# A change to a kernel

A Trainium2 kernel in raw Bass for eight cores. Each change is traced through the code before it is run; then its result is given, and at the end why.

## The inputs

From the reference program:

~~~python
kernel_name = 'mk_conv_preact_d2_conv_nchw512_ab1c07'
_drawn_inputs = setup_inputs
def setup_inputs(seed: int = 0):
    np.random.seed(seed)
    _w = jnp.asarray
    def _rec_inputs():
        import jax
        import jax.numpy as jnp
        _gk = jax.random.key(seed)
        x = -0.0002928 + 1 * jax.random.normal(jax.random.fold_in(_gk, 1), (8, 512, 32, 32), jnp.float32)
        return x
    x = _rec_inputs()
    def _L0_conv_setup():
        import jax, jax.numpy as jnp
        import numpy as np
        DIM = 512
        NUM_HEADS = 8
        KEY_DIM = 64
        VALUE_DIM = 64
        key = jax.random.key(seed)
        k1, k2, k3, k4, k5 = jax.random.split(key, 5)
        s = DIM ** (-0.5)
        x = jax.random.normal(k1, (8, DIM, 32, 32), dtype=jnp.float32)
        query_proj = jax.random.normal(k2, (NUM_HEADS, KEY_DIM, DIM), dtype=jnp.float32) * s
        key_proj = jax.random.normal(k3, (DIM, KEY_DIM), dtype=jnp.float32) * s
        value_proj = jax.random.normal(k4, (DIM, VALUE_DIM), dtype=jnp.float32) * s
        out_proj = jax.random.normal(k5, (DIM, NUM_HEADS, VALUE_DIM), dtype=jnp.float32) * s
        return {'x': x, 'query_proj': query_proj, 'key_proj': key_proj, 'value_proj': value_proj, 'out_proj': out_proj}
    _L0_conv_all = _L0_conv_setup()
    _L0_conv_in = {k: v for k, v in _L0_conv_all.items() if k in ('query_proj', 'key_proj', 'value_proj', 'out_proj', )}
    del _L0_conv_all
    def _L1_conv_setup():
        import jax, jax.numpy as jnp
        import numpy as np
        key = jax.random.key(seed)
        k1, k2, k3, k4, k5 = jax.random.split(key, 5)
        B, Cin, H, W = (64, 512, 28, 28)
        Cout, Rout, Rin, KH, KW = (512, 128, 128, 3, 3)
        scale = 0.05
        return {'x': jax.random.normal(k1, (B, Cin, H, W), dtype=jnp.float32), 'first_factor': jax.random.normal(k2, (Rin, Cin), dtype=jnp.float32) * scale, 'core_tensor': jax.random.normal(k3, (Rout, Rin, KH, KW), dtype=jnp.float32) * scale, 'last_factor': jax.random.normal(k4, (Cout, Rout), dtype=jnp.float32) * scale, 'bias': jax.random.normal(k5, (Cout,), dtype=jnp.float32) * scale}
    _L1_conv_all = _L1_conv_setup()
    _L1_conv_in = {k: v for k, v in _L1_conv_all.items() if k in ('first_factor', 'core_tensor', 'last_factor', 'bias', )}
    del _L1_conv_all
    return {
        "x": x,
        "L0_conv_query_proj": _L0_conv_in["query_proj"],
        "L0_conv_key_proj": _L0_conv_in["key_proj"],
        "L0_conv_value_proj": _L0_conv_in["value_proj"],
        "L0_conv_out_proj": _L0_conv_in["out_proj"],
        "L1_conv_first_factor": _L1_conv_in["first_factor"],
        "L1_conv_core_tensor": _L1_conv_in["core_tensor"],
        "L1_conv_last_factor": _L1_conv_in["last_factor"],
        "L1_conv_bias": _L1_conv_in["bias"],
    }
def setup_inputs(seed=0):
    import zlib
    import numpy as np
    out = dict(_drawn_inputs(seed))
    spreads = {}
    factors = {}
    for name, (base, spread) in spreads.items():
        noise = np.random.default_rng([zlib.crc32(name.encode()), seed]).standard_normal(out[name].shape)
        drawn = base * np.exp(spread * noise) if base else spread * noise
        out[name] = jnp.asarray(drawn.astype(out[name].dtype))
    for name, factor in factors.items():
        out[name] = (out[name] * factor).astype(out[name].dtype)
    return out
~~~

## The kernel

This version passes the check below. Parts that the changes do not touch are left out, as marked.

~~~python
from contextlib import ExitStack
import concourse.bass as bass
from concourse import mybir
F32 = mybir.dt.float32
F32R = mybir.dt.float32r
ALU = mybir.AluOpType
ACT = mybir.ActivationFunctionType
AX = mybir.AxisListType
P = 128
HALF = 512
EPS = 1e-5
def build_program(nc, x, kvq_w, query_w, out_w, first_w, core_w, last_w, bias_w, out):
    _, C, HGT, WID = x.shape
    N = HGT * WID
    CT = C // P
    PAIRS = 1 + query_w.shape[1]
# ... lines 17 to 19 left out
    HALVES = N // HALF
    GROUP = C // 32
    KD = 64
    assert HALVES == 2 and WID == 32 and RANK == P and PAIRS * P == C and TAPS == KW * KW
    UNITS = PAIRS * HALVES
# ... lines 25 to 30 left out
    PARTS = 2 * HALVES
# ... lines 32 to 44 left out
    OUT_WEIGHTS_AT = {(2 * p + 6, 0): p for p in range(PAIRS)}
    CORE_WEIGHTS_AT = {(2, 3): 0, (3, 0): 1, (3, 3): 2}
    QUERY_WEIGHTS_SCALED_AT, QUERY_WEIGHTS_HIGH_AT, QUERY_WEIGHTS_LOW_AT = (
        {(0, 2): 1, (1, 0): 2}, {(0, 3): 1, (1, 1): 2}, {(1, 0): 1, (1, 3): 2})
    UNIT_ORDER = [(0, 0), (0, 1)] + [(p, 0) for p in range(1, PAIRS)] + [(p, 1) for p in range(1, PAIRS)]
    LAST_WEIGHTS_AT = (0, 1)
    PIECES = [(0, HALF), (HALF, HALF // 2), (HALF + HALF // 2, HALF // 2)]
    RESULTS = len(PIECES) * CT
    LAST_WITHIN = {(1, 5): 0, (1, 8): 1, (2, 5): 4, (2, 8): 5}
    LAST_AFTER = [(), (2, 3), range(6, RESULTS)]
    ADDED_BY_POOL = (6, 7)
# ... lines 56 to 62 stand in the diff
        def sb(name, shape, dt=F32):
            return ctx.enter_context(nc.sbuf_tensor(name, shape, dt))
        def sem(name):
            return ctx.enter_context(nc.semaphore(name))
        x1 = sb("x1", [P, CT, N])
        xh, xl = sb("xh", [P, CT, N], F32R), sb("xl", [P, CT, N], F32R)
        qa = sb("qa", [P, 2, 2, HALF], F32R)
        qb = sb("qb", [P, 2, 2, HALF], F32R)
        qs = sb("qs", [P, 2, 2, HALF], F32R)
        ka, kb = sb("ka", [P, N], F32R), sb("kb", [P, N], F32R)
        v1, v2 = sb("v1", [P, MT, P], F32R), sb("v2", [P, MT, P], F32R)
# ... lines 74 to 76 left out
        osum = sb("osum", [P, 2, HALF])
        rbc = sb("rbc", [P, 2, HALF])
        onorm = sb("onorm", [P, HALF])
        kvqh, kvql = sb("kvqh", [P, CT, 2 * P], F32R), sb("kvql", [P, CT, 2 * P], F32R)
        wqh, wql = sb("wqh", [P, PAIRS - 1, CT, P], F32R), sb("wql", [P, PAIRS - 1, CT, P], F32R)
# ... lines 82 to 84 left out
        wo_raw = sb("wo_raw", [P, PAIRS, C])
        core_raw = sb("core_raw", [P, TAPS, P])
        ident = sb("ident", [P, P])
        neg_avg, avg_var, avg_all = sb("neg_avg", [P, P]), sb("avg_var", [P, P]), sb("avg_all", [P, P])
        eps_part = sb("eps_part", [P, 2 * PARTS])
        bias_col = sb("bias_col", [P, CT])
        neg_half = sb("neg_half", [P, CT])
        nmax2 = sb("nmax2", [P, QT, 2])
        nmax = sb("nmax", [P, 2, QT], F32R)
        sumt, rect = sb("sumt", [P, 2, QT]), sb("rect", [P, 2, QT])
        wq_raw = wo_raw[:, 0:PAIRS - 1, :].rearrange("p q (t n) -> p q t n", t=CT)
        kvq_raw = rbc[:].rearrange("p a b -> p (a b)").rearrange("p (t n) -> p t n", t=CT)
        last_raw = onorm[:]
# ... lines 98 to 104 stand in the diff
        late_centred, onorm_late = wo_raw[:, 0:CT - 1, :], wo_raw[:, PAIRS - 1, :]
        yh = ph[:].rearrange("p a b -> p (a b)")[:, 0:PADH * PADW].rearrange("p (r w) -> p r w", w=PADW)
        yl = pl[:].rearrange("p a b -> p (a b)")[:, 0:PADH * PADW].rearrange("p (r w) -> p r w", w=PADW)
        zh, zl = oth[:, 0, :], otl[:, 0, :]
        bounce = nc.dram_tensor("bounce", [2, HALF], F32, kind="Internal").ap()
        st = ctx.enter_context(nc.psum_tensor("st", [P, 2, 2, HALF], F32))
        ob = ctx.enter_context(nc.psum_tensor("ob", [P, 2, HALF], F32))
        ring = ctx.enter_context(nc.psum_tensor("ring", [P, 2, HALF], F32))
        st_bank = [st[:, 0, 0, :], st[:, 0, 1, :], st[:, 1, 0, :], st[:, 1, 1, :]]
        kv_bank = st_bank[0:2]
        v_bank = ob[:, 0, :].rearrange("p (m n) -> p m n", n=KD)
        first_max_bank = [st_bank[2], st_bank[3], ob[:, 0, :]]
        sums_bank = ob[:, 0, :].rearrange("p (t n) -> p t n", t=QT)
# ... lines 118 to 127 stand in the diff
                self.batches = [slice(*b) for b in batches]
                self.stats = sb(name + "_stats", [P, CT, PARTS, 3])
                self.dmean, self.spread = (sb(name + n, [P, CT, PARTS]) for n in ("_dm", "_sp"))
                self.neg_mean, self.vsum, self.rstd = (sb(name + n, [P, CT]) for n in ("_gm", "_vs", "_rs"))
                self.stat_done = sem(name + "_stat_done")
                self.mean_made = sem(name + "_mean_made")
                self.mean_kept = sem(name + "_mean_kept")
                self.dev_done = sem(name + "_dev_done")
                self.spread_done = sem(name + "_spread_done")
                self.var_made = sem(name + "_var_made")
                self.vsum_done = sem(name + "_vsum_done")
                self.rstd_done = sem(name + "_rstd_done")
                self.high_done = sem(name + "_high_done")
                self.low_dve = sem(name + "_low_dve")
                self.centred_done = sem(name + "_centred_done")
                self.low_pool = sem(name + "_low_pool")
# ... lines 144 to 147 left out
        n1, n2 = Norm("n1", [(0, 1), (1, 2), (2, 3), (3, 4)]), Norm("n2", [(0, 1), (1, 2), (2, 3), (3, 4)])
        avg_ready = sem("avg_ready")
        wq_scaled, wq_hi, wq_lo = sem("wq_scaled"), sem("wq_hi"), sem("wq_lo")
        wo_hi, wo_lo = sem("wo_hi"), sem("wo_lo")
        core_hi, core_lo = sem("core_hi"), sem("core_lo")
        last_hi, last_lo = sem("last_hi"), sem("last_lo")
        kv_made, k_hi, k_lo, kb_done, kv_kept = (sem(n) for n in ("kv_made", "k_hi", "k_lo", "kb_done", "kv_kept"))
# ... lines 155 to 163 left out
        low_dve, low_pool = sem("low_dve"), sem("low_pool")
# ... lines 165 to 172 left out
        y_made, y_hi, y_lo = sem("y_made"), sem("y_hi"), sem("y_lo")
        z_made, z_hi, z_lo = sem("z_made"), sem("z_hi"), sem("z_lo")
        last_made, last_done = sem("last_made"), sem("last_done")
        last_copied, last_pool = sem("last_copied"), sem("last_pool")
        out_stored = sem("out_stored")
        def ahead_tiles(s, k):
            if s == 0 and k < 2:
                return [(1, n) for n in ((2, 3, 4), (5, 6))[k]]
            if k == 3:
                return [(s + 2, n) for n in (0, 1) if s + 2 < SUBS]
            return [(s + 1, n) for n in ((2, 3), (4, 5, 6), (7,))[k] if s + 1 < SUBS]
# ... lines 184 to 190 stand in the diff
            return (n % QT, n // QT) if s == 0 else (n // 2, n % 2)
        ring_items = [("queries", 0), ("queries", 1), ("max", 1, 0), ("max", 1, 1)]
        for s in range(SUBS + 1):
            for k in range(STEPS):
                ring_items += [("max",) + item for item in ahead_tiles(s, k)]
                for kind, at in (("queries", QUERIES_AT), ("project", PROJECT_AT), ("partial", PARTIAL_AT),
                                 ("mean", MEAN_AT), ("var", VAR_AT)):
                    if (s, k) in at:
                        ring_items.append((kind, at[s, k]))
        place = {item: n for n, item in enumerate(ring_items)}
        counted = [("queries", 0)]
        for item in head:
# ... lines 203 to 217 left out
        def query_weights(pair):
            if pair == 0:
                return kvqh[:, :, P:2 * P], kvql[:, :, P:2 * P]
# ... lines 221 to 223 left out
        def three_pass(pe, bank, hi_lo_pairs, first=True, final=True):
# ... lines 225 to 233 left out
        def late_slot(t, i):
            return t[:, PAIRS - 1, HALF + i * BLK:HALF + (i + 1) * BLK]
# ... lines 236 to 249 left out
        def half(j):
            return slice(j * HALF, (j + 1) * HALF)
        def piece(n):
            return n // HALVES, half(n % HALVES)
        def result(n):
            p, c = n // CT, n % CT
            start, length = PIECES[p]
            return p, c, x1[:, c, start:start + length], last_bank[n % len(last_bank)][:, 0:length]
        def store(engine, n, count):
            c, (start, length) = n % CT, PIECES[n // CT]
            engine.dma_start(out[0, c * P:(c + count) * P].rearrange("(t p) h w -> p t (h w)", p=P)[:, :, start:start + length],
                             x1[:, c:c + count, start:start + length]).then_inc(out_stored, 16)
        block = ctx.enter_context(nc.Block())
# ... lines 263 to 283 stand in the diff
                if s < BROKEN:
                    sp.dma_start(row, nmax[:, s % 2, :].bitcast(F32)).then_inc(max_row, 16)
                else:
                    for a in range(2):
                        sp.dma_start(row[:, a, :], nmax[:, s % 2, 2 * a:2 * a + 2].bitcast(F32)).then_inc(max_row, 16)
            def spread_queries_high(u):
                sp.wait_ge(q_hi, u)
                for a in range(2):
                    src = qs[a * 64:a * 64 + 64, u % 2, 0, :].bitcast(F32)
                    sp.dma_start(qa[0:64, u % 2, a, :].bitcast(F32), src).then_inc(q_spread[a], 16)
                    sp.dma_start(qa[64:128, u % 2, a, :].bitcast(F32), src).then_inc(q_spread[a], 16)
            def spread_queries_low(u):
                sp.wait_ge(q_lo, u)
                for a in range(2):
                    sp.dma_start(qb[0:64, u % 2, a, :].bitcast(F32), qs[a * 64:a * 64 + 64, u % 2, 1, :].bitcast(F32)
                                 ).then_inc(ql_spread, 16)
            max_to_row(0)
# ... lines 301 to 312 stand in the diff
                    spread_queries_low(2)
                if (s - 1, 3) in QUERIES_AT:
                    spread_queries_high(QUERIES_AT[s - 1, 3])
                    spread_queries_low(QUERIES_AT[s - 1, 3])
                if s + 1 < SUBS:
                    max_to_row(s + 1)
                if 1 <= s <= BROKEN:
                    r = (s - 1) % 2
                    sp.wait_ge(o_kept, s)
                    sp.dma_start(sumt[:, r, :], osum[64:65, r, :]).then_inc(sums_turned, 16)
                    sp.wait_ge(rec_done, s)
                    sp.dma_start(bounce[r:r + 1, :].rearrange("o (p c) -> (o p) c", c=QT), rect[:, r, :]
                                 ).then_inc(rec_stored, 16)
                    sp.wait_ge(rec_stored, s * 16)
                    if s == 1:
# ... lines 328 to 333 stand in the diff
            sp.wait_ge(out_stored, (len(STORED_BY_SYNC) + 1) * 16)
            sp.wait_ge(max_row, max_rows(SUBS))
            for a in range(2):
                sp.wait_ge(q_spread[a], (UNITS - 1) * 32)
            sp.wait_ge(ql_spread, (UNITS - 1) * 32)
        @block.gpsimd
        def _(pool):
            pool.memset(v1[:].bitcast(F32), 1.0).then_inc(ones_ready, 1)
            pool.memset(neg_avg[:], -1.0 / (GROUP * PARTS)).then_inc(consts_ready, 1)
            pool.wait_ge(consts_ready, 1)
            blocks = neg_avg[:].rearrange("p (g j) -> p g j", j=GROUP)
# ... lines 345 to 353 left out
            pool.memset(ident[:], 0.0).then_inc(consts_ready, 1)
            pool.wait_ge(consts_ready, 6)
            pool.affine_select(out=ident[:], in_=ident[:], compare_op=ALU.not_equal, fill=1.0, base=0,
                               pattern=[[-1, P]], channel_multiplier=1).then_inc(consts_ready, 1)
            pool.memset(v2[:].bitcast(F32), 0.0).then_inc(consts_ready, 1)
            pool.memset(kb[:].bitcast(F32), 1.0).then_inc(consts_ready, 1)
            pool.wait_ge(consts_ready, 9)
            def inverse_deviation(norm, b):
                t = norm.batches[b]
                pool.wait_ge(norm.vsum_done, b + 1)
                pool.tensor_tensor(norm.rstd[:, t], norm.vsum[:, t], neg_half[:, t], ALU.pow
# ... lines 365 to 372 stand in the diff
                pool.wait_ge(norm.centred_done, c + 1)
                pool.wait_ge(norm.high_done, 2 * c + 2)
                pool.tensor_tensor(xl[:, c, half(1)], src, xh[:, c, half(1)].bitcast(F32), ALU.subtract
                                   ).then_inc(norm.low_pool, 1)
            def query_weights_scaled(q):
                pool.tensor_tensor(wq_raw[:, q], wq_raw[:, q], n1.rstd[:].rearrange("p (t n) -> p t n", n=1).to_broadcast(
                    [P, CT, P]), ALU.mult).then_inc(wq_scaled, 1)
            def query_weights_low(q):
                pool.wait_ge(wq_hi, q + 1)
                pool.tensor_tensor(wql[:, q], wq_raw[:, q], wqh[:, q].bitcast(F32), ALU.subtract).then_inc(wq_lo, 1)
            def centre_late(c):
                pool.wait_ge(n2.mean_kept, c + 1)
                pool.tensor_scalar(late_centred[:, c, :], x1[:, c, half(1)], n2.neg_mean[:, c:c + 1], 1.0,
# ... lines 386 to 388 left out
                pool.wait_ge(hi_done, n)
                pool.tensor_tensor(dst_lo, src, dst_hi.bitcast(F32), ALU.subtract).then_inc(lo_done, 1)
            def normalise(t):
                rows = slice((t % 2) * 64, (t % 2) * 64 + 64)
                pool.wait_ge(low_pool, (t + 2) * STEPS + 2)
                pool.wait_ge(rec_spread, (t + 1) * 16)
                if t == 0:
                    pool.wait_ge(last_lo, 1)
                if t % 2 == 0 and t >= 2:
                    pool.wait_ge(o_hi, t // 2)
                    pool.wait_ge(o_lo, t // 2)
# ... lines 400 to 412 stand in the diff
            pool.wait_ge(wq_scaled, 1)
            pool.wait_ge(k_hi, 2)
            pool.wait_ge(kv_kept, 1)
            pool.tensor_tensor(ka[KD:P, half(1)], kv_full[0:KD, half(1)], ka[0:KD, half(1)].bitcast(F32),
                               ALU.subtract).then_inc(k_lo_pool, 1)
            pool.wait_ge(k_lo_pool, 1)
            query_weights_low(0)
            pool.wait_ge(q_hi, 1)
            pool.wait_ge(q_kept, 1)
            pool.tensor_tensor(qs[:, 1, 1, :], q_full, qs[:, 1, 0, :].bitcast(F32), ALU.subtract).then_inc(q_lo, 1)
            pool.wait_ge(v_hi, 1)
            pool.wait_ge(v_kept, 1)
            pool.tensor_tensor(v2[:, :, 0:KD], v_full, v1[:, :, 0:KD].bitcast(F32), ALU.subtract).then_inc(v_lo, 1)
            for g in range(G):
# ... lines 427 to 432 left out
                pool.tensor_tensor(pl[:, g % 2, cols], pf[:, g % 2, cols],
                                   ph[:, g % 2, cols].bitcast(F32), ALU.subtract).then_inc(low_pool, 1)
                if step == LAST_WEIGHTS_AT:
                    pool.wait_ge(last_loaded, 16)
                    split(w3h[:], w3l[:], last_raw, last_hi, last_lo, 1)
                if step in CORE_WEIGHTS_AT:
                    n = CORE_WEIGHTS_AT[step]
                    pool.wait_ge(core_loaded, 16)
                    split(w2h[:, 3 * n:3 * n + 3], w2l[:, 3 * n:3 * n + 3], core_raw[:, 3 * n:3 * n + 3],
                          core_hi, core_lo, n + 1)
                if step in QUERY_WEIGHTS_SCALED_AT:
                    query_weights_scaled(QUERY_WEIGHTS_SCALED_AT[step])
                if step in QUERY_WEIGHTS_LOW_AT:
                    query_weights_low(QUERY_WEIGHTS_LOW_AT[step])
# ... lines 447 to 453 stand in the diff
                if step in GVAR_AT:
                    inverse_deviation(n2, GVAR_AT[step])
                if step in CENTRE_AT:
                    centre_late(CENTRE_AT[step])
                if step in CENTRED_LOW_AT:
                    c = CENTRED_LOW_AT[step]
                    centred_low(n2, c, late_centred[:, c, :])
            pool.wait_ge(av_made, G)
            for y in (yh, yl):
                pool.memset(y[:, 0::PADH - 1, :].bitcast(F32), 0.0).then_inc(y_zeroed, 1)
                pool.memset(y[:, 1:PADH - 1, 0::PADW - 1].bitcast(F32), 0.0).then_inc(y_zeroed, 1)
            centre_late(2)
            inverse_deviation(n2, 2)
            centred_low(n2, 2, late_centred[:, 2, :])
            inverse_deviation(n2, 3)
# ... lines 469 to 473 left out
        def _(act):
            def hi(dst, src, s):
                act.activation(dst, src, ACT.Copy).then_inc(s, 1)
            def centred_high(norm, c, halves=range(HALVES)):
                act.wait_ge(norm.mean_kept, norm.batch_of(c) + 1)
                for j in halves:
                    act.activation(xh[:, c, half(j)], x1[:, c, half(j)], ACT.Identity,
                                   bias=norm.neg_mean[:, c:c + 1]).then_inc(norm.high_done, 1)
            def scaled_high(norm, c, dst, src):
                act.activation(dst, src, ACT.Copy, scale=norm.rstd[:, c:c + 1]).then_inc(norm.w_hi, 1)
            def queries_high(u):
                item = ("queries", u)
                act.wait_ge(ring_made, made[item])
                if u > 2:
                    act.wait_ge(q_lo, u - 2)
                    for a in range(2):
                        act.wait_ge(q_spread[a], (u - 2) * 32)
                hi(tokens(qs[:, u % 2, 0, :]), pixels(ring_bank(item)), q_hi)
# ... lines 492 to 498 stand in the diff
            act.activation(avg_var[:], neg_avg[:], ACT.Copy, scale=-float(PARTS) / N).then_inc(avg_ready, 1)
            act.activation(avg_all[:], neg_avg[:], ACT.Copy, scale=-1.0).then_inc(avg_ready, 1)
            def spread(norm, c):
                act.wait_ge(norm.mean_kept, c + 1)
                act.activation(norm.spread[:, c, :], norm.stats[:, c, :, 1], ACT.Square, bias=norm.neg_mean[:, c:c + 1]
                               ).then_inc(norm.spread_done, 1)
            def query_weights_high(q):
                act.wait_ge(wq_scaled, q + 1)
                hi(wqh[:, q], wq_raw[:, q], wq_hi)
            spread(n1, 0)
# ... lines 509 to 520 left out
            for j in range(HALVES):
                act.wait_ge(kv_made, j + 1)
                hi(ka[0:KD, half(j)], kv_bank[j][0:KD, :], k_hi)
            act.wait_ge(n1.low_pool, CT)
            hi(kv_full[:, half(1)], kv_bank[1], kv_kept)
            query_weights_high(0)
            act.wait_ge(k_lo, 1)
            hi(kv_full[:, half(0)], kv_bank[0], kv_kept)
            for j in range(HALVES):
                hi(kb[0:KD, half(j)], kv_bank[j][0:KD, :], kb_done)
# ... lines 531 to 539 left out
            def keep_outputs(s):
# ... lines 541 to 543 left out
                hi(osum[:, s % 2, :], ob[:, s % 2, :], o_kept)
            for s in range(SUBS):
                for k in range(STEPS):
# ... lines 547 to 550 left out
                    if g >= 2:
                        act.wait_ge(low_dve, g - 1)
                        act.wait_ge(low_pool, g - 1)
# ... lines 554 to 566 left out
                    if (s, k) in FACTOR_HIGH_AT:
                        c = FACTOR_HIGH_AT[s, k]
                        act.wait_ge(first_loaded, 16)
                        act.wait_ge(n2.rstd_done, c + 1)
                        scaled_high(n2, c, w1h[:, c, :], first_raw[:, c, :])
# ... lines 572 to 578 left out
            for c in range(2, CT):
                centred_high(n2, c)
                act.wait_ge(n2.rstd_done, c + 1)
                scaled_high(n2, c, w1h[:, c, :], first_raw[:, c, :])
            for j in range(HALVES):
# ... lines 584 to 591 left out
            act.wait_ge(bias_loaded, 16)
# ... lines 593 to 599 left out
        def _(pe):
            def group_mean(norm, b, bank):
                t = norm.batches[b]
                pe.wait_ge(norm.stat_done, t.stop * HALVES)
                pe.matmul(norm_columns(norm, b, bank), neg_avg[:], norm.stats[:, t, :, 1], start=True, stop=True
                          ).then_inc(norm.mean_made, 1)
            def variance_within(norm, b, bank):
                t = norm.batches[b]
                cols = norm_columns(norm, b, bank)
                pe.wait_ge(norm.stat_done, t.stop * HALVES)
# ... lines 610 to 617 left out
            def ring_bank_free(item):
# ... lines 619 to 636 left out
                elif kind == "mean":
                    pe.wait_ge(n2.mean_kept, rest[0] + 1)
                else:
                    pe.wait_ge(n2.vsum_done, rest[0] + 1)
            def queries_tile(u, c):
                pair, j = unit_at(u)
                mm = three_pass(pe, ring_bank(("queries", u)),
                                [(*(w[:, c, :] for w in query_weights(pair)), xh[:, c, half(j)], xl[:, c, half(j)])],
# ... lines 645 to 647 left out
            def queries(u):
                ring_bank_free(("queries", u))
                if u - 2 < PAIRS - 1:
                    pe.wait_ge(wq_lo, u - 1)
                for c in range(CT):
                    queries_tile(u, c)
            def keys_values_tile(j, c):
                mm = three_pass(pe, kv_bank[j], [(kvqh[:, c, 0:P], kvql[:, c, 0:P], xh[:, c, half(j)], xl[:, c, half(j)])],
                                c == 0, c == CT - 1)
                if c == CT - 1:
                    mm.then_inc(kv_made, 1)
# ... lines 659 to 672 left out
            def scores(g, i):
# ... lines 674 to 676 left out
                if i == 0 and g == 0:
                    pe.wait_ge(kb_done, HALVES)
# ... lines 679 to 690 left out
            def outputs(g, i):
# ... lines 692 to 701 left out
                pe.wait_ge((low_dve, low_pool)[i], g + 1)
# ... lines 703 to 705 left out
            def project_out(n, bank, pairs):
                tok = slice(n * P, (n + 1) * P)
                return three_pass(pe, bank, [(oth[:, p, tok], otl[:, p, tok], *query_weights(p))
                                             for p in pairs], pairs[0] == 0, pairs[-1] == PAIRS - 1)
            def first_factor_tile(c):
                pe.wait_ge(n2.w_hi, c + 1)
                for halves in ((0, 1),) if c < CT - 1 else ((0,), (1,)):
                    for j in halves:
                        pe.wait_ge(n2.high_done, 2 * c + j + 1)
                        pe.matmul(y_bank[j], w1h[:, c, :], xh[:, c, half(j)], start=(c == 0), stop=False)
                        if j == 0:
                            pe.wait_ge(n2.w_lo, c + 1)
                        pe.matmul(y_bank[j], w1l[:, c, :], xh[:, c, half(j)], start=False, stop=False)
                    for j in halves:
                        if j == 1 and c < CT - 1:
                            pe.wait_ge(n2.low_pool, c + 1)
                        else:
                            pe.wait_ge(n2.low_dve, c + j + 1)
                        mm = pe.matmul(y_bank[j], w1h[:, c, :], xl[:, c, half(j)], start=False, stop=(c == CT - 1))
                        if c == CT - 1:
                            mm.then_inc(y_made, 1)
            def warm_up(times, bank):
                for _ in range(times):
                    pe.matmul(bank, v1[:, 0, :], v1[:, 0:HALF // P, :].rearrange("p m n -> p (m n)"),
                              start=True, stop=True)
            def high_products(c):
                pe.wait_ge(n1.w_hi, c + 1)
                pe.wait_ge(n1.high_done, 2 * c + 1)
                pe.matmul(kv_bank[0], kvqh[:, c, 0:P], xh[:, c, half(0)], start=(c == 0), stop=False)
                pe.matmul(q0_bank, kvqh[:, c, P:2 * P], xh[:, c, half(0)], start=(c == 0), stop=False)
                pe.wait_ge(n1.high_done, 2 * c + 2)
                pe.matmul(kv_bank[1], kvqh[:, c, 0:P], xh[:, c, half(1)], start=(c == 0), stop=False)
            def low_weight_products(c):
                pe.wait_ge(n1.w_lo, c + 1)
                pe.matmul(kv_bank[0], kvql[:, c, 0:P], xh[:, c, half(0)], start=False, stop=False)
                pe.matmul(q0_bank, kvql[:, c, P:2 * P], xh[:, c, half(0)], start=False, stop=False)
                pe.matmul(kv_bank[1], kvql[:, c, 0:P], xh[:, c, half(1)], start=False, stop=False)
            def low_pixel_products(c):
# ... lines 744 to 766 stand in the diff
            def first_variance(c):
                group_variance(n1, c, ob[:, 1, :])
            q0_bank = ring_bank(("queries", 0))
            pe.wait_ge(ones_ready, 1)
            warm_up(WARM_FIRST, st_bank[3])
            pe.wait_ge(consts_ready, 9)
            pe.wait_ge(avg_ready, 2)
            first_mean(0)
            warm_up(WARM_BESIDE_NORM[0], st_bank[3])
            first_variance(0)
            warm_up(WARM_BESIDE_NORM[1], st_bank[3])
            pe.wait_ge(n1.stat_done, 3)
            warm_up(WARM_BESIDE_NORM[2], st_bank[3])
            first_mean(1)
            warm_up(WARM_BESIDE_NORM[3], st_bank[3])
            first_variance(1)
# ... lines 783 to 796 stand in the diff
            last_tile_products(3)
            for kind, *item in head:
                if kind == "tile":
                    u, c = item
                    if u == 2 and c == 0:
                        pe.wait_ge(wq_lo, 1)
                    queries_tile(u, c)
                elif kind == "max":
                    s, n = item
                    if (s, n) == (0, 0):
                        pe.wait_ge(k_lo, 1)
# ... lines 808 to 810 left out
                else:
                    pe.wait_ge(kv_kept, HALVES)
# ... lines 813 to 816 left out
            def late_bank(n):
                return ring_bank(("partial", n)) if n < 6 else st_bank[n - 6]
            def late_denominators(i):
# ... lines 820 to 822 left out
                for t in range(QT):
                    mm = pe.matmul(sums_bank[:, t, 0:1], osum[:, i, t * P:(t + 1) * P], ident[:, KD:KD + 1],
# ... lines 825 to 832 left out
            for g in range(G + LAG):
# ... lines 834 to 856 left out
                if (s, k) in PROJECT_AT:
                    n = PROJECT_AT[s, k]
                    ring_bank_free(("project", n))
                    pe.wait_ge(o_lo, PAIRS + 1)
                    pe.wait_ge(wo_lo, PAIRS)
                    project_out(n, ring_bank(("project", n)), range(PAIRS)).then_inc(ring_made, 1)
                if (s, k) in PARTIAL_AT:
                    n = PARTIAL_AT[s, k]
                    ring_bank_free(("partial", n))
                    pe.wait_ge(o_lo, PAIRS + 2)
# ... lines 867 to 871 left out
                if (s, k) == (SUBS, 0):
                    pe.wait_ge(o_lo, PAIRS + 3)
# ... lines 874 to 882 left out
            def last_pair(n):
                project_out(n, late_bank(n), range(PAIRS - 1, PAIRS)).then_inc(op_made, 1)
# ... lines 885 to 891 left out
            project_out(6, late_bank(6), range(2, PAIRS - 1))
            project_out(7, late_bank(7), range(1))
            group_mean(n2, 2, st_bank[2])
            variance_within(n2, 2, st_bank[3])
            pe.wait_ge(o_lo, UNITS + 1)
            last_pair(6)
            project_out(7, late_bank(7), range(1, PAIRS - 1))
            group_variance(n2, 2, st_bank[3])
# ... lines 900 to 906 left out
            warm_up(WARM_BEFORE_FIRST_FACTOR, st_bank[3])
# ... lines 908 to 928 left out
            pe.wait_ge(core_lo, len(CORE_WEIGHTS_AT))
# ... lines 930 to 946 left out
        def _(dve):
            def lo(dst, full, high, s):
                return dve.tensor_tensor(dst, full, high.bitcast(F32), ALU.subtract).then_inc(s, 1)
            def statistics(norm, n):
                c, j = n // HALVES, n % HALVES
                dve.bn_stats(norm.stats[:, c, 2 * j:2 * j + 2, :].rearrange("p a b -> p (a b)"),
                             x1[:, c, half(j)]).then_inc(norm.stat_done, 1)
            def mean_and_spread(norm, b, bank):
# ... lines 955 to 957 left out
                dve.tensor_reduce(norm.neg_mean[:, t], norm_columns(norm, b, bank).rearrange("p (c q) -> p c q", q=PARTS),
                                  AX.X, ALU.add).then_inc(norm.mean_kept, 1)
                if norm is n1:
                    return
                dve.wait_ge(norm.mean_kept, b + 1)
# ... lines 963 to 968 left out
            def variance(norm, b, bank):
                t = norm.batches[b]
                dve.wait_ge(norm.var_made, b + 1)
                dve.tensor_reduce(norm.vsum[:, t],
                                  norm_columns(norm, b, bank).rearrange("p (c q) -> p c q", q=PARTS),
                                  AX.X, ALU.add).then_inc(norm.vsum_done, 1)
            def centred_low(norm, c, j=0):
                dve.wait_ge(norm.high_done, 2 * c + j + 1)
                dve.scalar_tensor_tensor(xl[:, c, half(j)], x1[:, c, half(j)], norm.neg_mean[:, c:c + 1],
                                         xh[:, c, half(j)].bitcast(F32), ALU.add, ALU.subtract
                                         ).then_inc(norm.low_dve, 1)
# ... lines 980 to 984 left out
            def first_weights_low(c):
                scaled_low(n1, c, kvql[:, c, :], kvq_raw[:, c, :], kvqh[:, c, :])
# ... lines 987 to 1007 left out
                                  negate=True).then_inc(max_read, 1)
            def join_max(s):
                dve.wait_ge(max_read, 2 * QT * (s + 1))
                if s >= 2:
                    dve.wait_ge(max_row, max_rows(s - 1))
                dve.tensor_reduce(nmax[:, s % 2, :], nmax2[:], AX.X, ALU.min).then_inc(max_done, 1)
            def low(g):
                dve.wait_ge(exp_full, g + 1)
                dve.wait_ge(exp_hi, g + 1)
                if g >= 2:
# ... lines 1018 to 1024 stand in the diff
                    half_statistics(c, j)
            tile_statistics(0)
            mean_and_spread(n1, 0, ob[:, 0, :])
            half_statistics(1, 0)
            variance(n1, 0, ob[:, 1, :])
            half_statistics(1, 1)
            centred_low(n1, 0)
            mean_and_spread(n1, 1, ob[:, 0, :])
            half_statistics(2, 0)
            variance(n1, 1, ob[:, 1, :])
# ... lines 1035 to 1043 stand in the diff
            variance(n1, 3, ob[:, 1, :])
            centred_low(n1, 2)
            first_weights_low(2)
            centred_low(n1, 3)
            first_weights_low(3)
            dve.wait_ge(q0_hi, 1)
            dve.tensor_copy(qa[KD:P, 0, 0, :], qa[0:KD, 0, 0, :].bitcast(F32)).then_inc(q0_copied, 1)
            dve.wait_ge(k_hi, 1)
            lo(ka[KD:P, half(0)], kv_bank[0][0:KD, :], ka[0:KD, half(0)], k_lo)
            for n in range(FIRST_MAXIMA):
                reduce_max(0, n)
# ... lines 1055 to 1059 left out
            def finished_low(c):
                scaled_low(n2, c, w1l[:, c, :], first_raw[:, c, :], w1h[:, c, :])
                centred_low(n2, c)
# ... lines 1063 to 1068 left out
            def late_normalised(i):
                dve.wait_ge(late_rec_spread, i + 1)
                for a in range(2):
                    mm = dve.tensor_tensor(onorm_late[a * KD:(a + 1) * KD, i * BLK:(i + 1) * BLK],
                                           osum[0:KD, i, a * BLK:(a + 1) * BLK], rec_bank[i][:, a * BLK:(a + 1) * BLK],
# ... lines 1074 to 1079 left out
            for s in range(SUBS + 1):
                for k in range(STEPS):
# ... lines 1082 to 1111 left out
                    if (s, k) in PROJECT_AT:
# ... lines 1113 to 1115 left out
                        dve.tensor_tensor(x1[:, c, cols], ring_bank(("project", n)), x1[:, c, cols], ALU.add
# ... lines 1117 to 1127 left out
            def add_attention(n):
                c, cols = piece(n)
                dve.wait_ge(op_made, n - 3)
                dve.tensor_tensor(x1[:, c, cols], late_banks[n - 4], x1[:, c, cols], ALU.add).then_inc(x1_done, 1)
# ... lines 1132 to 1134 left out
            late_banks = [ring_bank(("partial", 4)), ring_bank(("partial", 5)), st_bank[0], st_bank[1]]
# ... lines 1136 to 1142 left out
            mean_and_spread(n2, 2, st_bank[2])
            add_attention(6)
            late_statistics(6)
            variance(n2, 2, st_bank[3])
            centred_low(n2, 2)
            add_attention(7)
            late_statistics(7)
            scaled_low(n2, 2, w1l[:, 2, :], first_raw[:, 2, :], w1h[:, 2, :])
            mean_and_spread(n2, 3, ring[:, 0, :])
            variance(n2, 3, ring[:, 1, :])
            centred_low(n2, 3)
            centred_low(n2, 3, 1)
            scaled_low(n2, 3, w1l[:, 3, :], first_raw[:, 3, :], w1h[:, 3, :])
            for j in range(HALVES):
# ... lines 1157 to 1159 left out
            dve.wait_ge(bias_loaded, 16)
# ... lines 1161 to 1168 left out
def kernel(x, L0_conv_query_proj, L0_conv_key_proj, L0_conv_value_proj, L0_conv_out_proj,
# ... lines 1170 to 1179 left out
    core = np.asarray(L1_conv_core_tensor)
    weights = {
        "kvq_w": rows_to_partitions(np.concatenate([np.asarray(L0_conv_key_proj), np.asarray(L0_conv_value_proj),
                                                    query[0].reshape(P, dim).T], 1)),
        "query_w": np.ascontiguousarray(query[1:].transpose(3, 0, 2, 1)),
        "out_w": rows_to_partitions(np.asarray(L0_conv_out_proj).reshape(dim, -1).T),
        "first_w": rows_to_partitions(np.asarray(L1_conv_first_factor).T),
# ... lines 1187 to 1199 left out
~~~

## The check

Each version is built for the chip and then run in the instruction-level simulator with its race detector on. The run must end, and the outputs must be finite and agree with the reference within bounds. A version can fail by a data race, a semaphore race, a deadlock, NaN or inf, wrong values, a read of memory that it has not written, or a refusal by the build. The simulator fills memory that was never written with NaN and refuses most reads of bytes that still belong to an earlier tile. The race detector takes semaphore waits and drains, with what follows from them, as order. Queue order serves between TensorE's matmuls and transposes, except in the row-tile case below; on another engine it does not order a compute instruction's write after an earlier compute instruction's read, whatever the distance. It also counts as data races, when nothing orders them, two engines on one PSUM bank and 32-partition quadrant, reads included; two matmuls from different row tiles of one tiling mode into one bank and quadrant; and two Pool instructions in which different Q7 cores both read or both write the same 16 partitions, the cores being counted from each operand's start partition. A wait on an engine's compute instruction covers its earlier compute instructions. Most reads of SBUF or PSUM bytes last written under another tensor's name are refused, padding included.

## Change 1, to the kernel above

~~~diff
--- before.py
+++ after.py
@@ -56,7 +56,7 @@
     STORED_BY_SYNC = [(0, 1), (1, 1), (2, 1), (3, 1), (4, 2), (8, 2), (10, 2)]
     Z_LOW_AFTER = {1: 1, 5: 2}
     ADDED_BY_DVE = [n for n in range(RESULTS) if n not in ADDED_BY_POOL]
-    WARM_FIRST, WARM_BESIDE_NORM = 12, (2, 3, 2, 2, 2)
+    WARM_FIRST, WARM_BESIDE_NORM = 12, (2, 3, 2, 2, 2, 2, 1)
     WARM_BEFORE_FIRST_FACTOR = 2
     ctx = ExitStack()
     with ctx:
@@ -98,7 +98,7 @@
         first_raw = core_raw[:, CT:2 * CT, :]
         v_full, q_full = rbc[:, 0, :].rearrange("p (m n) -> p m n", n=KD), rbc[:, 1, :]
         kv_full = osum[:].rearrange("p a b -> p (a b)")
-        centred = osum[:, 0, :]
+        centred = [osum[:, c % 2, :] for c in range(CT)]
         last_kept = [pf[:, 0, 0:HALF // 2], pf[:, 0, HALF // 2:HALF]]
         rect_wide = [core_raw[:, i * QT // 2:(i + 1) * QT // 2, :].rearrange("p a b -> p (a b)").rearrange(
             "p (t n) -> p t n", t=QT) for i in range(2)]
@@ -118,10 +118,11 @@
         rec_bank = [ob[0:KD, 0, :], ob[0:KD, 1, :]]
         y_bank, z_bank = [ob[:, 0, :], ob[:, 1, :]], [*st_bank[0:2], ring[:, 0, :]]
         last_bank = [st_bank[2], st_bank[3], ob[:, 0, :], ob[:, 1, :]]
-        x_loaded = [sem(f"x{c}_loaded") for c in range(CT)]
-        kvq_loaded, wq_loaded = [sem(f"kvq{h}_loaded") for h in range(2)], sem("wq_loaded")
+        x_loaded = [[sem(f"x{c}{j}_loaded") for j in range(HALVES)] for c in range(CT)]
+        kvq_loaded, wq_loaded = [sem(f"kvq{c}_loaded") for c in range(CT)], sem("wq_loaded")
         last_loaded, core_loaded = sem("last_loaded"), sem("core_loaded")
-        first_loaded, wo_loaded, bias_loaded = sem("first_loaded"), sem("wo_loaded"), sem("bias_loaded")
+        first_loaded, bias_loaded = sem("first_loaded"), sem("bias_loaded")
+        wo_loaded = [sem(f"wo{p}_loaded") for p in range(PAIRS)]
         ones_ready, consts_ready = sem("ones_ready"), sem("consts_ready")
         class Norm:
             def __init__(self, name, batches):
@@ -184,7 +185,8 @@
         def ahead_early(s, k):
             return not (k == 3 and s % 2 == 0)
         FIRST_MAXIMA = 2 * QT
-        head = [("tile", 1, c) for c in range(CT - 1)] + [("max", 0, n) for n in range(3)] + [("tile", 1, CT - 1)]
+        head = [("tile", 1, c) for c in range(2)] + [("max", 0, n) for n in range(3)]
+        head += [("tile", 1, c) for c in range(2, CT)]
         head += [("max", 0, n) for n in range(3, 6)] + [("tile", 2, 0), ("max", 0, 6), ("max", 0, 7), ("tile", 2, 1)]
         head += [("turn values",), ("tile", 2, 2), ("tile", 2, 3), ("max", 1, 0), ("max", 1, 1)]
         def max_tile(s, n):
@@ -263,21 +265,27 @@
         @block.sync
         def _(sp):
             def load_x(c):
-                sp.dma_start(x1[:, c, :].rearrange("p (o n) -> p o n", o=1),
-                             x[0:1, c * P:(c + 1) * P].rearrange("o p h w -> p o (h w)")).then_inc(x_loaded[c], 16)
-            def load_weights(h):
-                sp.dma_start(kvq_raw[:, 2 * h:2 * h + 2, :],
-                             kvq_w[:, 2 * h:2 * h + 2, :]).then_inc(kvq_loaded[h], 16)
+                tile = x[0:1, c * P:(c + 1) * P].rearrange("o p h w -> p o (h w)")
+                for j in range(HALVES):
+                    sp.dma_start(x1[:, c, half(j)].rearrange("p (o n) -> p o n", o=1), tile[:, :, half(j)]
+                                 ).then_inc(x_loaded[c][j], 16)
+            def load_weights(c):
+                sp.dma_start(kvq_raw[:, c, :], kvq_w[:, c, :]).then_inc(kvq_loaded[c], 16)
+            def load_out_weights(p):
+                sp.dma_start(wo_raw[:, p, :], out_w[:, p, :]).then_inc(wo_loaded[p], 16)
             load_x(0)
             load_x(1)
             load_weights(0)
             load_x(2)
+            load_weights(1)
             load_x(3)
-            load_weights(1)
+            load_weights(2)
+            load_weights(3)
             sp.dma_start(wq_raw, query_w).then_inc(wq_loaded, 16)
             sp.dma_start(last_raw, last_w).then_inc(last_loaded, 16)
             sp.dma_start(core_raw[:].rearrange("p t n -> p (t n)"), core_w).then_inc(core_loaded, 16)
             sp.dma_start(bias_col[:], bias_w).then_inc(bias_loaded, 16)
+            load_out_weights(PAIRS - 1)
             def max_to_row(s):
                 sp.wait_ge(max_done, s + 1)
                 row = sub_queries(qb, slice(KD, KD + 1), s).bitcast(F32)
@@ -301,12 +309,6 @@
             spread_queries_high(1)
             spread_queries_low(1)
             for s in range(SUBS + 1):
-                if s == 6:
-                    sp.wait_ge(core_lo, len(CORE_WEIGHTS_AT))
-                    sp.dma_start(first_raw, first_w).then_inc(first_loaded, 16)
-                if s == 4:
-                    sp.wait_ge(wq_lo, PAIRS - 1)
-                    sp.dma_start(wo_raw[:], out_w).then_inc(wo_loaded, 16)
                 if s == 2:
                     sp.wait_ge(st_made, 2 * STEPS)
                     spread_queries_high(2)
@@ -328,6 +330,12 @@
                         sp.wait_ge(v_lo, 1)
                     sp.dma_start(rbc[0:64, r, :], bounce[r:r + 1, :].to_broadcast([64, HALF])
                                  ).then_inc(rec_spread, 16)
+                if s in (2, 4, 6):
+                    sp.wait_ge(wq_lo, PAIRS - 1)
+                    load_out_weights(s // 2 - 1)
+                if s == 8:
+                    sp.wait_ge(core_lo, len(CORE_WEIGHTS_AT))
+                    sp.dma_start(first_raw, first_w).then_inc(first_loaded, 16)
             for n, count in STORED_BY_SYNC:
                 sp.wait_ge(last_done, ADDED_BY_DVE.index(n + count - 1) + 1)
                 store(sp, n, count)
@@ -365,8 +373,8 @@
                                    ).then_inc(norm.rstd_done, 1)
             def centre(norm, c, dst):
                 pool.wait_ge(norm.mean_kept, norm.batch_of(c) + 1)
-                if c > 0:
-                    pool.wait_ge(norm.low_pool, c)
+                if c > 1:
+                    pool.wait_ge(norm.low_pool, c - 1)
                 pool.tensor_scalar(dst, x1[:, c, half(1)], norm.neg_mean[:, c:c + 1], 1.0, ALU.add, ALU.mult
                                    ).then_inc(norm.centred_done, 1)
             def centred_low(norm, c, src):
@@ -400,13 +408,16 @@
                 pool.tensor_tensor(onorm[rows, :], osum[0:64, t % 2, :], rbc[0:64, t % 2, :], ALU.mult
                                    ).then_inc(o_norm, 1)
                 pool.wait_ge(o_norm, t + 1)
-            for c in range(CT - 1):
-                centre(n1, c, centred)
+            for c in range(2):
+                centre(n1, c, centred[c])
                 inverse_deviation(n1, c)
-                centred_low(n1, c, centred)
-            inverse_deviation(n1, CT - 1)
-            centre(n1, CT - 1, centred)
-            centred_low(n1, CT - 1, centred)
+                centred_low(n1, c, centred[c])
+            centre(n1, 2, centred[2])
+            inverse_deviation(n1, 2)
+            centre(n1, 3, centred[3])
+            inverse_deviation(n1, 3)
+            centred_low(n1, 2, centred[2])
+            centred_low(n1, 3, centred[3])
             pool.wait_ge(wq_loaded, 16)
             pool.wait_ge(n1.rstd_done, CT)
             query_weights_scaled(0)
@@ -447,7 +458,7 @@
                 if step in OUT_WEIGHTS_AT:
                     p = OUT_WEIGHTS_AT[step]
                     pool.wait_ge(ring_made, made["queries", UNIT_ORDER.index((p, 1))])
-                    pool.wait_ge(wo_loaded, 16)
+                    pool.wait_ge(wo_loaded[p], 16)
                     split(*query_weights(p), wo_raw[:, p, :].rearrange("p (t n) -> p t n", t=CT), wo_hi, wo_lo, p + 1)
                 if step[1] == 1 and step[0] >= 2:
                     normalise(step[0] - 2)
@@ -492,7 +503,7 @@
             def first_queries_high(a, rows):
                 hi(tokens(qa[rows, 0, a, :]), pixels(ring_bank(("queries", 0))[a * 64:a * 64 + 64]), q0_hi)
             def first_weights_high(c):
-                act.wait_ge(kvq_loaded[c // 2], 16)
+                act.wait_ge(kvq_loaded[c], 16)
                 act.wait_ge(n1.rstd_done, n1.batch_of(c) + 1)
                 scaled_high(n1, c, kvqh[:, c, :], kvq_raw[:, c, :])
             act.wait_ge(consts_ready, 3)
@@ -744,23 +755,23 @@
                 pe.wait_ge(n1.low_dve, c + 1)
                 pe.matmul(kv_bank[0], kvqh[:, c, 0:P], xl[:, c, half(0)], start=False, stop=False)
                 pe.matmul(q0_bank, kvqh[:, c, P:2 * P], xl[:, c, half(0)], start=False, stop=False)
+            def second_half_low_pixels(c):
                 pe.wait_ge(n1.low_pool, c + 1)
-                pe.matmul(kv_bank[1], kvqh[:, c, 0:P], xl[:, c, half(1)], start=False, stop=False)
+                return pe.matmul(kv_bank[1], kvqh[:, c, 0:P], xl[:, c, half(1)], start=False, stop=(c == CT - 1))
             def last_tile_products(c):
-                pe.wait_ge(n1.high_done, 2 * c + 2)
-                pe.wait_ge(n1.low_dve, c + 1)
                 pe.wait_ge(n1.w_hi, c + 1)
+                pe.wait_ge(n1.high_done, 2 * c + 1)
                 pe.matmul(q0_bank, kvqh[:, c, P:2 * P], xh[:, c, half(0)], start=False, stop=False)
                 pe.matmul(kv_bank[0], kvqh[:, c, 0:P], xh[:, c, half(0)], start=False, stop=False)
-                pe.matmul(q0_bank, kvqh[:, c, P:2 * P], xl[:, c, half(0)], start=False, stop=False)
-                pe.matmul(kv_bank[0], kvqh[:, c, 0:P], xl[:, c, half(0)], start=False, stop=False)
-                pe.matmul(kv_bank[1], kvqh[:, c, 0:P], xh[:, c, half(1)], start=False, stop=False)
+                low_pixel_products(c)
                 pe.wait_ge(n1.w_lo, c + 1)
                 pe.matmul(q0_bank, kvql[:, c, P:2 * P], xh[:, c, half(0)], start=False, stop=True).then_inc(ring_made, 1)
                 pe.matmul(kv_bank[0], kvql[:, c, 0:P], xh[:, c, half(0)], start=False, stop=True).then_inc(kv_made, 1)
+                pe.wait_ge(n1.high_done, 2 * c + 2)
+                pe.matmul(kv_bank[1], kvqh[:, c, 0:P], xh[:, c, half(1)], start=False, stop=False)
                 pe.matmul(kv_bank[1], kvql[:, c, 0:P], xh[:, c, half(1)], start=False, stop=False)
-                pe.wait_ge(n1.low_pool, c + 1)
-                pe.matmul(kv_bank[1], kvqh[:, c, 0:P], xl[:, c, half(1)], start=False, stop=True).then_inc(kv_made, 1)
+                second_half_low_pixels(c - 1)
+                second_half_low_pixels(c).then_inc(kv_made, 1)
             def first_mean(c):
                 group_mean(n1, c, ob[:, 0, :])
                 variance_within(n1, c, ob[:, 1, :])
@@ -783,14 +794,20 @@
             warm_up(WARM_BESIDE_NORM[4], st_bank[3])
             high_products(0)
             low_pixel_products(0)
+            second_half_low_pixels(0)
+            pe.wait_ge(n1.stat_done, 5)
+            warm_up(WARM_BESIDE_NORM[5], st_bank[3])
             first_mean(2)
             low_weight_products(0)
+            first_variance(2)
             high_products(1)
-            first_variance(2)
+            pe.wait_ge(n1.stat_done, 7)
+            warm_up(WARM_BESIDE_NORM[6], st_bank[3])
             first_mean(3)
             low_pixel_products(1)
+            second_half_low_pixels(1)
+            first_variance(3)
             low_weight_products(1)
-            first_variance(3)
             high_products(2)
             low_pixel_products(2)
             low_weight_products(2)
@@ -1018,7 +1035,7 @@
                     dve.wait_ge(av_made, g - 1)
                 lo(pl[:, g % 2, 0:HALF], pf[:, g % 2, 0:HALF], ph[:, g % 2, 0:HALF], low_dve)
             def half_statistics(c, j):
-                dve.wait_ge(x_loaded[c], 16)
+                dve.wait_ge(x_loaded[c][j], 16)
                 statistics(n1, HALVES * c + j)
             def tile_statistics(c):
                 for j in range(HALVES):
@@ -1035,9 +1052,8 @@
             half_statistics(2, 1)
             first_weights_low(0)
             mean_and_spread(n1, 2, ob[:, 0, :])
-            half_statistics(3, 0)
+            tile_statistics(3)
             variance(n1, 2, ob[:, 1, :])
-            half_statistics(3, 1)
             centred_low(n1, 1)
             mean_and_spread(n1, 3, ob[:, 0, :])
             first_weights_low(1)
~~~

### Trace

1. The diff, in order.
   - `WARM_BESIDE_NORM` grows to seven entries.
   - `centred` becomes a list alternating over the two halves of `osum`.
   - `x_loaded` becomes [c][j], `kvq_loaded` becomes [c], and `wo_loaded` becomes [p].
   - `head` puts three maxima inside the tiles of queries 1.
   - Sync loads x in halves, kvq per tile and `wo_raw` per pair. Pair 3 loads at the start, pairs 0 to 2 at s = 2, 4, 6, and `first_raw` moves from s = 6 to s = 8.
   - Pool `centre` waits on `low_pool` only for c > 1, and the Pool prologue is reordered. The wait before the weight split becomes `wo_loaded[p]`.
   - ACT waits on `kvq_loaded[c]`.
   - PE moves the second-half low-pixel matmul into `second_half_low_pixels` and reorders its prologue over `kv_bank`, `q0_bank` and `ob`.
   - DVE waits per half, and `tile_statistics(3)` now stands before `variance(n1, 2)`.

2. Warm-up indices. The calls use [0] to [6], and the tuple has seven entries. They write `st_bank[3]` from `v1`, behind `ones_ready`. The first later use seen is as a first-maximum bank, by the same PE queue. Closed.

3. `centred` on `osum`. Pool centres c = 0 into `osum[:,0]`, and low 0 brings `low_pool` to 1. Then c = 1 goes into `osum[:,1]`, and `low_pool` reaches 2. `centre(n1, 2, ...)` waits `low_pool` >= 1, so the read by low 0 is complete before half 0 is overwritten. `centre(n1, 3, ...)` waits >= 2, which covers half 1. Low 2 waits `centred_done` >= 3 and low 3 waits >= 4; the increments come in the order 0, 1, 2, 3. ACT then writes `kv_full`, the same bytes, behind `act.wait_ge(n1.low_pool, CT)`. Closed.

4. Does the x load in halves leave a reader uncovered? DVE waits `x_loaded[c][j]` before each `bn_stats`. `group_mean` waits `stat_done` >= 2(c+1), and `mean_kept` follows from it, so ACT and Pool readers stand behind both halves. Shapes are [128, 1, 512] on both sides. Each semaphore takes one increment of 16. Closed.

5. kvq per tile: `kvq_raw[:, c, :]` is [128, 256], as is `kvq_w[:, c, :]`. ACT waits `kvq_loaded[c]`, and DVE's low weights read beside `kvqh`, whose wait is in left-out lines. The later overwrite of `rbc` has its guards partly left out, but they do not change.

6. `wo_raw`. `wq_raw` and `late_centred` take pairs 0 to 2, so the early load of pair 3 meets no other user until the late `onorm_late`. The loads at s = 2, 4, 6 wait `wq_lo` >= 3, which Pool reaches at (1, 3). That low pass waits `wq_hi`, so the ACT read is also over. Pool consumes pairs at (6,0), (8,0), (10,0) and (12,0), each behind its own semaphore. Could sync at s = 2 block Pool? Pool at (1, 3) needs only sync's earlier rounds. Nothing closes a cycle in the printed lines. `first_raw` at s = 8 still follows the `core_lo` wait.

7. `head`. Queries 1 stays open in a ring bank while maxima 0 to 2 go to `first_max_bank` (st 2, st 3, ob 0). These are different banks, so the `first_mm` clear of one group does not touch the other. `k_lo` comes from DVE after `k_hi` and `q0_hi`, which follow `kv_made` and the first `ring_made`; both precede the head. No cycle.

8. Accumulation into `kv_bank[1]`. `high_products(0)` starts it. The low pixels of c = 0 and 1 are added in the prologue, c = 2 by `second_half_low_pixels(c - 1)` inside the last tile, and c = 3 with `stop` and `kv_made`. Every term appears once. `low_pixel_products(3)` adds both first-half terms.

9. Progress of the prologue. PE waits `low_pool` >= 1 before mean 2; Pool needs `vsum_done` 1 and `high_done` 2, both earlier. PE waits `low_pool` >= 2 before variance 3; Pool needs `vsum_done` 2 and `high_done` 4. Pool waits `vsum_done` 4 before low 2, and PE asks for low 2 only in the last tile. `stat_done` 5 and 7 come without the PE steps behind them. No deadlock.

10. PSUM banks of the norm. `first_mean(c)` is `group_mean` into `ob[:, 0, :]`, then `variance_within(n1, c, ob[:, 1, :])`. DVE `variance(n1, c - 1, ob[:, 1, :])` reads that second bank. What orders this read before the next `variance_within`? The printed wait is `pe.wait_ge(norm.stat_done, t.stop * HALVES)`.
    - c = 1: `stat_done` >= 4. DVE's fourth statistics follow `variance(n1, 0)`. Ordered.
    - c = 2: `stat_done` >= 6. `half_statistics(2, 1)` follows `variance(n1, 1)`. Ordered.
    - c = 3, old code: `stat_done` >= 8 came from `half_statistics(3, 1)`, after `variance(n1, 2)`. Ordered.
    - c = 3, new code: DVE does mean 2, `tile_statistics(3)` (counts 7 and 8), then `variance(n1, 2)`. A count of 8 no longer covers the reduce.

11. Could another PE wait cover it? Between `first_variance(2)` and `first_mean(3)` stand `high_products(1)`, with `w_hi` >= 2 and `high_done` >= 3 and 4, and the new `stat_done` >= 7. `w_hi` 2 rests on `rstd_done` 2, so on `vsum_done` 2, not 3. `low_pixel_products(1)` waits `low_dve` >= 2, which does follow variance 2 on DVE, but it stands after `first_mean(3)`. None covers it.

12. The bank 0 side: `group_mean(3)` against DVE's mean 2 read is safe, since mean 2 still precedes statistics 7. Bank 1 remains: a PE write and a VectorE read of `ob[:, 1, :]`, all quadrants. The Trainium skill's PSUM page counts any two engines on one bank and quadrant at once as a collision, whatever the columns, so separate `norm_columns` would not help. The rest of `variance_within` is left out; a `vsum_done` wait there would order it, but none is printed.

13. Weighing. The reuse of `osum`, most of all `centre(n1, 2)`, closes on `low_pool`. The removed cover between `variance(n1, 2)` and `variance_within(n1, 3)` does not close in printed lines, and it exists in the happens-before order whatever the timing. The forecast is a data race on PSUM bank `ob[:, 1, :]`, with the left-out lines of `variance_within` as the one way to a pass.

Verdict before the run: it fails with a data race (chance of passing: 23 in 100).

### Result

The version failed with a data race.

~~~text
PsumBankConflict: PSUM bank conflict (core 0): PE WRITE(ob) and the earlier DVE READ(ob) both use PSUM bank 5, partitions 0-31, and nothing orders them: the earlier instruction is DVE instruction #16 and engine PE is only synchronized with DVE instructions through #15.
Prior Instruction I-3140 : DVE TensorReduce wait:S[n1_var_made]>=3 out=[dt.float32@n1_vs_set+2:[[4, 128], [1, 1]]] in=[dt.float32@ob_set+520:[[1024, 128], [4, 1], [1, 4]]] op=AluOpType.add axis=AxisListType.X  update:S[n1_vsum_done]++1
Current Instruction I-1390 :  PE Matmult wait:S[n1_stat_done]>=8 out=[dt.float32@ob_set+524:[[1024, 128], [1, 4]]] in=[dt.float32@eps_part_set:[[8, 128], [1, 4]], dt.float32@avg_var_set:[[128, 128], [1, 128]]] start_tensor_calc=True stop_tensor_calc=False tile_size=(128, 128) tile_position=(0, 0) 
~~~

## Trying a fix

Step 10 found this. DVE instruction #16 is `variance(n1, 2, ...)`, and PE's `stat_done` >= 8 reaches only #15, so `variance_within(n1, 3, ...)` meets its read in bank 5. PE must wait `vsum_done` >= c; in `first_mean` this keeps the new DVE order.

~~~diff
--- before.py
+++ after.py
@@ -775,4 +775,6 @@
             def first_mean(c):
                 group_mean(n1, c, ob[:, 0, :])
+                if c > 0:
+                    pe.wait_ge(n1.vsum_done, c)
                 variance_within(n1, c, ob[:, 1, :])
             def first_variance(c):
~~~

For c = 3 the wait covers `variance(n1, 2)`, which needs only `var_made` 3 from the earlier `first_variance(2)`; c = 1 and 2 close likewise. No cycle appears, and each later `vsum_done` increment follows the matching wait through `var_made`. The remaining risk is a second fault hidden by this stop, in the reordered head or the split `wo_raw` loads, whose guards are partly left out. The pass is more likely. Chance of passing: 85 in 100.

The patched version passed the check.

The run confirms that the wait orders the bank 5 pair and that the check finds no further fault behind it; the patched version was not run on a chip. The patch cures the fault. At c = 1 and 2 the wait adds nothing to `stat_done`. At c = 3 it gives up an overlap of `variance_within` with the reduce. `variance(n1, 2, ...)` back between the halves of tile 3 would also mend it.

## Why change 1 failed

The rule that decides the case is the Trainium skill's, on its PSUM page: two engines may not use one bank and quadrant unordered, reads included. Before the change the last statistics of tile 3 stood behind the reduce on DVE, so the waits of `group_mean` and `variance_within` on their count protected the bank by DVE's program order alone.

On a chip the skill page gives `PSUM_COLLISION`, status 1004 and wrong data for the colliding read, also at disjoint columns. The harm depends on the two accesses overlapping in time. A chip run of this version: not run.

The trace in hindsight. The forecast was right. Step 10 decided it, and step 11 ruled out the `w_hi`, `high_done` and `stat_done` waits between. Step 12 left open a `vsum_done` wait in the unprinted lines of `variance_within`. The result settles that none there orders the pair, and the patched version passes once `first_mean` supplies one. Steps 5 and 6 touch left-out lines and say so or keep to printed ones.

To carry over. When an engine's counted instructions are moved ahead of one of its reads or writes, recount what each wait on that count still covers. A wait that covered the access only because a counted instruction followed it no longer does; on a PSUM bank and quadrant shared by two engines that matters even where the columns are disjoint.
